# A change to a kernel

A Trainium2 kernel in Tile for eight cores. Each change is traced through the code before it is run; then its result is given, and at the end why.

## The inputs

From the reference program:

~~~python
kernel_name = 'mk_adaln_ffn_d1_seqx_r4_6d815f'
~~~

The reference program's inputs, by name, type and shape, before any split over the cores:

~~~text
x: bfloat16 [64, 64, 256]
cond_512: bfloat16 [64, 128]
L0_cond_down_project: bfloat16 [256, 64]
L0_cond_down_gamma: bfloat16 [128, 64]
L0_cond_down_beta: bfloat16 [128, 64]
L0_cond_up_project: bfloat16 [64, 256]
L0_cond_up_gamma: bfloat16 [128, 256]
L0_cond_up_beta: bfloat16 [128, 256]
L0_ffn_attn_norm_w: bfloat16 [256]
L0_ffn_ffn_norm_w: bfloat16 [256]
L0_ffn_qkv_w: bfloat16 [256, 1536]
L0_ffn_qkv_b: bfloat16 [1536]
L0_ffn_proj_w: bfloat16 [1024, 256]
L0_ffn_proj_b: bfloat16 [256]
L0_ffn_attn_sink: bfloat16 [16]
L0_ffn_gate_w: bfloat16 [256, 32]
L0_ffn_gate_b: bfloat16 [32]
L0_ffn_W_up: bfloat16 [32, 256, 512]
L0_ffn_W_down: bfloat16 [32, 256, 256]
~~~

## The kernel

This version passes the check below.

~~~python
import numpy as np
import concourse.bass as bass
from concourse import mybir
from concourse.libnrt import PhysicalAddress, get_dma_mask_from_physical, logical_to_physical_core_id
BF = mybir.dt.bfloat16
F16 = mybir.dt.float16
F32 = mybir.dt.float32
AF = mybir.ActivationFunctionType
ALU = mybir.AluOpType
AX = mybir.AxisListType
def input_shard_spec():
    ax = ("core_a", "core_b", "hbm")
    return {"x": (ax, None, None), "cond_512": (ax, None)}
def const_tables():
    pos = np.arange(64, dtype=np.float32) / 32.0
    inv = (1.0 / 150000.0 ** (np.arange(0, 64, 2, dtype=np.float32) / 64.0)).astype(np.float32)
    f = inv[:, None] * pos[None, :]
    cos = np.repeat(np.cos(f), 2, axis=0)
    sin = np.repeat(np.sin(f), 2, axis=0)
    cos = np.concatenate([cos, cos], 0)
    sin = np.concatenate([sin, sin], 0)
    rope = np.stack([cos, sin, cos / 8, sin / 8, sin / 8, -cos / 8], 1)
    ident = np.eye(128, dtype=np.float32)
    q = np.arange(128) % 64
    mask = np.where(np.arange(64)[None, :] > q[:, None], -1e30, 0.0).astype(np.float32)
    tri = (np.arange(128)[:, None] < np.arange(32)[None, :]).astype(np.float32)
    ev = np.arange(128, dtype=np.float32)[:, None]
    iota = np.broadcast_to(np.arange(128, dtype=np.float32)[None, :], (128, 128))
    return np.concatenate([ident, rope.reshape(128, 384), mask, tri, ev, iota], 1).astype(np.float32)
def bc(ap, axis, n):
    a = ap.unsqueeze(axis)
    shp = list(a.shape)
    shp[axis] = n
    return a.to_broadcast(shp)
def kernel(tc, ins, outs):
    nc = tc.nc
    E = 32
    x, cond = ins["x"], ins["cond_512"]
    L = {k[3:]: v for k, v in ins.items() if k.startswith("L0_")}
    import contextlib
    with contextlib.ExitStack() as st:
        wp = st.enter_context(tc.sbuf_pool(name="wp", bufs=1))
        bp = st.enter_context(tc.sbuf_pool(name="bp", bufs=1))
        sp = st.enter_context(tc.sbuf_pool(name="sp", bufs=2))
        pp = st.enter_context(tc.psum_pool(name="pp", bufs=3))
        cur = [0]
        nc.scalar.preload_act_table_set("natural_log_exp_and_others") if hasattr(nc.scalar, "preload_act_table_set") else nc.preload_act_table_set("natural_log_exp_and_others")
        def bank(dt=F32, shape=(128, 512), g=None):
            return pp.tile(list(shape), dt, name=f"bk{cur[0] if g is None else g}")
        def W(shape, dt, name):
            return wp.tile(list(shape), dt, name=name)
        ya = pp.tile([128, 4, 256], F32, name="ya", bufs=1)
        ones = W([128, 128], BF, "ones")
        nc.vector.memset(ones[:], 1.0)
        for _ in range(7):
            nc.tensor.matmul(ya[:, 0:2, :].rearrange("p i n -> p (i n)"), ones[:], bc(ones[:], 1, 4), start=True, stop=True, skip_group_check=True)
        x_sb = bp.tile([128, 4, 256], BF, name="x_sb")
        cond_sb = W([8, 128], BF, "cond_sb")
        ctab = W([128, 128], F32, "ctab")
        ctr = bp.tile([128, 609], F32, name="big")
        dgb = W([128, 2, 64], BF, "dgb")
        ugb = W([128, 2, 256], BF, "ugb")
        pd = W([128, 2, 64], BF, "pd")
        pu = W([128, 256], BF, "pu")
        wq = W([128, 2, 512], BF, "wq")
        wqs = bp.tile([128, 4096], BF, name="yT")
        wqv = wqs[:, 0:2048].rearrange("p (k n) -> p k n", k=2)
        qbv = W([1, 256], BF, "qbv")
        wo = W([128, 8, 256], BF, "wo")
        wg = W([128, 2, 32], BF, "wg")
        gb = W([1, 32], BF, "gb")
        wup = W([128, E, 2, 512], BF, "wup")
        wdn = W([128, E, 2, 256], BF, "wdn")
        tabs = nc.inline_tensor(const_tables(), name="ctabs")
        qkvb = L["ffn_qkv_b"]
        vr = W([24, 64], BF, "vr")
        nr = W([6, 128], BF, "nr")
        srow = W([1, 16], BF, "srow")
        nc.sync.dma_start(out=x_sb[:], in_=x[:, :, :].flatten().rearrange("(i p d) -> p i d", p=128, d=256))
        nc.scalar.dma_start(out=cond_sb[:], in_=cond[:, :])
        nc.sync.dma_start(out=ctab[:, 0:128], in_=tabs[:, 0:128])
        nc.sync.dma_start(out=ctr[:], in_=tabs[:, 128:737])
        nc.scalar.dma_start(out=dgb[:, 0, :], in_=L["cond_down_gamma"][:, :])
        nc.scalar.dma_start(out=dgb[:, 1, :], in_=L["cond_down_beta"][:, :])
        nc.scalar.dma_start(out=pd[:], in_=L["cond_down_project"][:, :].rearrange("(k p) h -> p k h", p=128))
        nc.sync.dma_start(out=ugb[:, 0, :], in_=L["cond_up_gamma"][:, :])
        nc.sync.dma_start(out=ugb[:, 1, :], in_=L["cond_up_beta"][:, :])
        nc.sync.dma_start(out=pu[0:64, :], in_=L["cond_up_project"][:, :])
        nc.sync.dma_start(out=pu[64:128, :], in_=L["cond_up_project"][:, :])
        nc.sync.dma_start(out=wqv, in_=L["ffn_qkv_w"][:, 0:1024].rearrange("(k p) n -> p k n", p=128))
        nc.sync.dma_start(out=wq[:], in_=L["ffn_qkv_w"][:, 1024:1536].rearrange("(k p) n -> p k n", p=128))
        nc.gpsimd.dma_start(out=nr[0:2, :], in_=L["ffn_attn_norm_w"][:].rearrange("(k p) -> k p", p=128))
        nc.gpsimd.dma_start(out=nr[2:4, :], in_=L["ffn_ffn_norm_w"][:].rearrange("(k p) -> k p", p=128))
        nc.gpsimd.dma_start(out=nr[4:6, :], in_=L["ffn_proj_b"][:].rearrange("(k p) -> k p", p=128))
        nc.gpsimd.dma_start(out=vr[:], in_=qkvb[:].rearrange("(r d) -> r d", d=64))
        nc.gpsimd.dma_start(out=srow[:], in_=L["ffn_attn_sink"][:].unsqueeze(0))
        nc.gpsimd.dma_start(out=qbv[:], in_=qkvb[1280:1536].unsqueeze(0))
        nc.gpsimd.dma_start(out=gb[:], in_=L["ffn_gate_b"][:].unsqueeze(0))
        wov = L["ffn_proj_w"][:, :].rearrange("(g h r d) n -> h d g r n", g=2, h=2, r=4)
        for hh in range(2):
            for g in range(2):
                nc.sync.dma_start(out=wo[hh * 64:hh * 64 + 64, g * 4:g * 4 + 4, :], in_=wov[hh][:, g])
        nc.sync.dma_start(out=wg[:], in_=L["ffn_gate_w"][:, :].rearrange("(k p) n -> p k n", p=128))
        for e in range(0, E, 4):
            nc.sync.dma_start(out=wup[:, e:e + 4].rearrange("p e k n -> p (e k) n"),
                              in_=L["ffn_W_up"][e:e + 4].rearrange("e (k p) n -> p (e k) n", p=128))
            nc.sync.dma_start(out=wdn[:, e:e + 4].rearrange("p e k n -> p (e k) n"),
                              in_=L["ffn_W_down"][e:e + 4].rearrange("e (k p) n -> p (e k) n", p=128))
        idb = W([128, 128], BF, "idb")
        idh = W([128, 128], F16, "idh")
        rope = W([128, 6, 64], F16, "rope")
        maskt = W([128, 64], BF, "maskt")
        nc.vector.tensor_copy(idb[:], ctab[:, 0:128])
        nc.gpsimd.tensor_copy(idh[:], ctab[:, 0:128])
        nc.gpsimd.tensor_copy(rope[:].rearrange("p a b -> p (a b)"), ctr[:, 0:384])
        nc.gpsimd.tensor_copy(maskt[:], ctr[:, 384:448])
        S0, S1, S2, N1, ST = 20, 17, 13, 76, 4
        SS = S1 + S2
        trib = W([32, 32], BF, "trib")
        nc.gpsimd.tensor_copy(trib[:], ctr[0:32, 448:480])
        iop = W([32, N1], F32, "iop")
        nc.gpsimd.tensor_scalar(iop[:], ctr[0:32, 481:481 + N1], 1.0, None, op0=ALU.add)
        evb = W([32, 1], BF, "evb")
        nc.gpsimd.tensor_copy(evb[:], ctr[0:32, 480:481])
        tvb = W([32, 4], BF, "tvb")
        for i in range(4):
            nc.gpsimd.memset(tvb[:, i:i + 1], float(i))
        onesf = W([128, 128], F32, "onesf")
        nc.vector.memset(onesf[:], 1.0)
        nhalf = W([128, 1], F32, "nhalf")
        nc.vector.memset(nhalf[:], -0.5)
        vrr = W([24, 64], BF, "vrr")
        v2_ = vr[:].rearrange("p (j t) -> p t j", t=2)
        r2_ = vrr[:].rearrange("p (j t) -> p t j", t=2)
        nc.gpsimd.tensor_scalar(r2_[:, 0], v2_[:, 1], -1.0, None, op0=ALU.mult)
        nc.gpsimd.tensor_copy(r2_[:, 1], v2_[:, 0])
        wkr = W([128, 2, 256], BF, "wkr")
        for k in range(2):
            src = wq[:, k, 0:256].rearrange("p (j t) -> p t j", t=2)
            dst = wkr[:, k, :].rearrange("p (j t) -> p t j", t=2)
            nc.gpsimd.tensor_scalar(dst[:, 0], src[:, 1], -1.0, None, op0=ALU.mult)
            nc.gpsimd.tensor_copy(dst[:, 1], src[:, 0])
        wqp = W([128, 2, 8, 128], BF, "wqp")
        condT = W([128, 8], BF, "condT")
        t = bank(BF, (128, 1024))
        nc.tensor.transpose(t[:, 0:8], cond_sb[:], idb[0:8, 0:8])
        nc.vector.tensor_copy(condT[:], t[:, 0:8])
        xT = W([128, 2, 512], BF, "xT")
        t = bank(BF, (128, 1024))
        for k in range(2):
            for i in range(4):
                nc.tensor.transpose(t[:, k * 512 + i * 128:k * 512 + i * 128 + 128], x_sb[:, i, k * 128:k * 128 + 128], idb[:])
        for k in range(2):
            nc.scalar.copy(xT[:, k, :], t[:, k * 512:k * 512 + 512])
        cdx = sp.tile([128, 8, 64], BF, name=f"ab{cur[0]}", bufs=2)
        nc.vector.tensor_copy(cdx[:], bc(condT[:], 2, 64))
        wd = sp.tile([128, 2, 8, 64], BF, name=f"pT{cur[0]}", bufs=1)
        dbb = sp.tile([128, 8, 64], BF, name=f"kt{cur[0]}", bufs=2)
        for hb in range(2):
            t = bank()
            t4 = t[:].rearrange("p (b two h) -> p b two h", b=4, two=2)
            for b in range(4):
                bb = hb * 4 + b
                nc.tensor.matmul(t[:, b * 128:b * 128 + 128], condT[:, bb:bb + 1].to_broadcast([128, 128]),
                                 dgb[:].rearrange("p a h -> p (a h)"), start=True, stop=True)
            nc.vector.tensor_tensor(wd[:, :, hb * 4:hb * 4 + 4, :], bc(pd[:], 2, 4), bc(t4[:, :, 0, :], 1, 2), op=ALU.mult)
            nc.scalar.copy(dbb[:, hb * 4:hb * 4 + 4, :], t4[:, :, 1, :])
        act = W([128, 4, 64], BF, "act")
        t = bank()
        for i in range(4):
            for par in range(2):
                b = 2 * i + par
                o = t[par * 64:par * 64 + 64, i * 64:i * 64 + 64]
                for n, lhs in enumerate([wd[:, 0, b, :], wd[:, 1, b, :], dbb[:, b, :], dbb[:, b, :]]):
                    nc.tensor.matmul(o, lhs, xT[:, n % 2, b * 64:b * 64 + 64], start=(n == 0), stop=(n == 3))
        nc.scalar.activation(act[:].rearrange("p i t -> p (i t)"), t[:, 0:256], AF.Relu)
        h0 = bp.tile([128, 2, 512], F32, name="h0")
        wu = sp.tile([128, 4, 256], BF, name="p20", bufs=1)
        ubb = sp.tile([128, 4, 256], BF, name="p21", bufs=1)
        for i in range(4):
            t = bank()
            nc.tensor.matmul(t[:], cdx[:, 2 * i:2 * i + 2, :].rearrange("p a h -> p (a h)"),
                             ugb[:].rearrange("p a h -> p (a h)"), start=True, stop=True)
            nc.vector.tensor_tensor(wu[:, i, :], pu[:], t[:, 0:256], op=ALU.mult)
            nc.scalar.copy(ubb[:, i, :], t[:, 256:512])
        for par in range(2):
            t = bank()
            t4 = t[:].rearrange("p (d i q) -> p d i q", d=2, i=4)
            ph = slice(par * 64, par * 64 + 64)
            for d in range(2):
                nc.tensor.matmul(t4[:, d], idb[:], xT[:, d, :].rearrange("p (i a q) -> p a i q", a=2, q=64)[:, par],
                                 start=(d == 0), stop=False, skip_group_check=True)
            for d in range(2):
                for i in range(4):
                    for lhs in (wu, ubb):
                        nc.tensor.matmul(t4[:, d, i, :], lhs[ph, i, d * 128:d * 128 + 128],
                                         act[ph, i, :], start=False, stop=True, skip_group_check=True)
            for d in range(2):
                o = h0[:, d, :].rearrange("p (i a q) -> p a i q", a=2, q=64)[:, par]
                if par == 0:
                    nc.scalar.copy(o, t4[:, d])
                else:
                    nc.vector.tensor_copy(o, t4[:, d])
        vec = W([128, 26], F32, "vec")
        t = bank(BF, (128, 1024))
        for hh in range(2):
            nc.tensor.transpose(t[hh * 64:hh * 64 + 64, 0:24], vr[:], idb[0:24, 0:24])
            nc.tensor.transpose(t[hh * 64:hh * 64 + 64, 24:48], vrr[:], idb[0:24, 0:24])
        nc.tensor.transpose(t[:, 48:54], nr[:], idb[0:6, 0:6])
        t2 = bank()
        for hh in range(2):
            nc.tensor.matmul(t2[hh * 64:hh * 64 + 64, 0:16], ones[0:1, 0:64], srow[:], start=True, stop=True)
        nc.tensor.matmul(t2[:, 16:48], ones[0:1, :], gb[:], start=True, stop=True)
        for hh in range(2):
            hs = slice(hh * 64, hh * 64 + 64)
            nc.vector.tensor_copy(vec[hs, 0:8].rearrange("p (g r) -> p g r", g=2),
                                  t[hs, 0:16].rearrange("p (g h r) -> p h g r", g=2, h=2)[:, hh])
            nc.vector.tensor_copy(vec[hs, 8:10], t[hs, 16 + hh:20:2])
            nc.vector.tensor_copy(vec[hs, 10:12], t[hs, 40 + hh:44:2])
            nc.vector.tensor_copy(vec[hs, 18:26].rearrange("p (g r) -> p g r", g=2),
                                  t2[hs, 0:16].rearrange("p (g h r) -> p h g r", g=2, h=2)[:, hh])
        nc.vector.tensor_copy(vec[:, 12:18], t[:, 48:54])
        gbb = W([128, 32], F32, "gbb")
        nc.vector.tensor_copy(gbb[:], t2[:, 16:48])
        qbf = vec[:, 0:8]
        kbf = [vec[:, 8:10], vec[:, 10:12]]
        nwf = vec[:, 12:16].rearrange("p (a k) -> p a k", a=2)
        pbf = vec[:, 16:18]
        sinkf = vec[:, 18:26]
        for k in range(2):
            for g in range(2):
                nc.vector.tensor_copy(wqp[:, k, g * 4:g * 4 + 4, :].rearrange("p r (h d) -> p r h d", h=2),
                                      wqv[:, k, g * 512:g * 512 + 512].rearrange("p (h r d) -> p r h d", h=2, r=4))
        wgs = W([128, 2, 32], F32, "wgs")
        for k in range(2):
            nc.gpsimd.tensor_scalar(wgs[:, k, :], wg[:, k, :], nwf[:, 1, k:k + 1], None, op0=ALU.mult)
        epsc = W([128, 1], F32, "epsc")
        nc.gpsimd.memset(epsc[:], 1e-5)
        rst = {}
        rtok = {}
        def rms_a(src, g, fast=True, tok=False, mid=None):
            cur[0] = g
            ts = slice(g * 256, g * 256 + 256)
            sq = sp.tile([128, 2, 256], BF, name=f"sq{g}", bufs=1)
            if False:
                nc.scalar.activation(sq[:], src[:, :, ts], AF.Square, scale=1.0 / 16)
            else:
                for k in range(2):
                    nc.scalar.activation(sq[:, k, :], src[:, k, ts], AF.Square, scale=1.0 / 16)
            t = bank()
            if fast:
                if tok:
                    for j in range(2):
                        for k in range(2):
                            nc.tensor.matmul(t[:, 256 + j:257 + j], sq[:, k, j * 128:j * 128 + 128], ones[:, 0:1], start=(k == 0), stop=(k == 1))
                    rs = rtok[g] = sp.tile([128, 2], F32, name=f"rs{g}", bufs=1)
                    nc.scalar.activation(rs[:], t[:, 256:258], AF.Ln, bias=epsc[:])
                    nc.scalar.activation(rs[:], rs[:], AF.Exp, scale=-0.5)
                    if mid:
                        mid()
                for k in range(2):
                    nc.tensor.matmul(t[:, 0:256], ones[:], sq[:, k, :], start=(k == 0), stop=(k == 1))
                rb = sp.tile([128, 256], F32, name=f"dg{g}", bufs=1)
                nc.scalar.activation(rb[:], t[:, 0:256], AF.Ln, bias=epsc[:])
                nc.scalar.activation(rb[:], rb[:], AF.Exp, scale=-0.5)
                rst[g] = rb
                return
            for j in range(2):
                for k in range(2):
                    nc.tensor.matmul(t[:, 256 + j:257 + j], sq[:, k, j * 128:j * 128 + 128], ones[:, 0:1], start=(k == 0), stop=(k == 1))
            rs = sp.tile([128, 2], F32, name=f"rs{g}", bufs=1)
            nc.vector.tensor_scalar(rs[:], t[:, 256:258], 1e-5, None, op0=ALU.add)
            nc.gpsimd.tensor_tensor(rs[:], rs[:], nhalf[:].to_broadcast([128, 2]), op=ALU.pow)
            rst[g] = rtok[g] = rs
        def rms_b(src, out, wsel, g, fast=True, eng=None, part=None):
            cur[0] = g
            ts = slice(g * 256, g * 256 + 256)
            if fast or part == 1:
                rb = rst[g]
            else:
                dg = sp.tile([128, 256], F32, name=f"dg{g}", bufs=1)
                for j in range(2):
                    nc.vector.tensor_scalar(dg[:, j * 128:j * 128 + 128], ctab[:, 0:128], rst[g][:, j:j + 1], None, op0=ALU.mult)
                rb = bank()
                for j in range(2):
                    nc.tensor.matmul(rb[:, j * 128:j * 128 + 128], onesf[:], dg[:, j * 128:j * 128 + 128], start=True, stop=True)
                rst[g] = rb
            if part == 0:
                return
            if eng is not None:
                for k in range(2):
                    eng.tensor_tensor(out[:, k, ts], xw[:, k, :], rb[:, 0:256], op=ALU.mult)
                return
            for k in range(2):
                nc.vector.scalar_tensor_tensor(out[:, k, ts], src[:, k, ts], nwf[:, wsel, k:k + 1], rb[:, 0:256], op0=ALU.mult, op1=ALU.mult)
        hT = bp.tile([128, 2, 512], F16, name="hT")
        h2 = bp.tile([128, 2, 512], F16, name="h2")
        v_sb = W([128, 4, 256], F16, "v_sb")
        kr = W([128, 2, 2, 512], F16, "kr")
        qr = bp.tile([128, 8, 2, 512], F16, name="big")
        yT = bp.tile([128, 4096], F16, name="yT")[:].rearrange("p (c t) -> p c t", c=8)
        x2 = h0
        kst, qst = {}, {}
        def k_mm(g, gp):
            cur[0] = g
            ts = slice(g * 256, g * 256 + 256)
            ab = sp.tile([128, 2, 256], F16, name=f"ab{g}", bufs=2)
            t = bank()
            for w in range(2):
                for k in range(2):
                    lhs = wq[:, k, gp * 128:gp * 128 + 128] if w == 0 else wkr[:, k, gp * 128:gp * 128 + 128]
                    nc.tensor.matmul(t[:, w * 256:w * 256 + 256], lhs, hT[:, k, ts], start=(k == 0), stop=(k == 1))
            for w in range(2):
                nc.scalar.activation(ab[:, w, :], t[:, w * 256:w * 256 + 256], AF.Identity, bias=kbf[w][:, gp:gp + 1])
            kst[g, gp] = ab
        def k_rope(g, gp):
            ts = slice(g * 256, g * 256 + 256)
            ab = kst[g, gp]
            for s in range(2):
                tt = sp.tile([128, 2, 256], F16, name=f"kt{g}", bufs=2)
                nc.vector.tensor_tensor(tt[:].rearrange("p w (b t) -> p w b t", b=4), ab[:].rearrange("p w (b t) -> p w b t", b=4),
                                        bc(rope[:, 2 + 2 * s:4 + 2 * s, :], 2, 4), op=ALU.mult)
                nc.vector.tensor_tensor(kr[:, gp, s, ts], tt[:, 0, :], tt[:, 1, :], op=ALU.add)
        def q_mm(g, c0):
            cur[0] = g
            ts = slice(g * 256, g * 256 + 256)
            t = bank()
            qa = qst[g, c0] = sp.tile([128, 2, 256], F16, name=f"qa{g}", bufs=2 + 2 * g)
            for c in (c0, c0 + 1):
                for k in range(2):
                    nc.tensor.matmul(t[:, (c - c0) * 256:(c - c0) * 256 + 256], wqp[:, k, c, :], hT[:, k, ts], start=(k == 0), stop=(k == 1))
            for c in (c0, c0 + 1):
                nc.scalar.activation(qa[:, c - c0, :], t[:, (c - c0) * 256:(c - c0) * 256 + 256], AF.Identity, bias=qbf[:, c:c + 1])
        def q_rope(g, c0):
            ts = slice(g * 256, g * 256 + 256)
            qa = qst[g, c0]
            for c in (c0, c0 + 1):
                nc.vector.tensor_tensor(qr[:, c, :, ts].rearrange("p s (b t) -> p s b t", b=4),
                                        bc(qa[:, c - c0, :].rearrange("p (b t) -> p b t", b=4), 1, 2),
                                        bc(rope[:, 0:2, :], 2, 4), op=ALU.mult)
        def vpart(g):
            cur[0] = g
            t = bank()
            for i in (2 * g, 2 * g + 1):
                o = t[:, (i % 2) * 256:(i % 2) * 256 + 256]
                for k in range(2):
                    nc.tensor.matmul(o, hT[:, k, i * 128:i * 128 + 128], wq[:, k, 256:512], start=(k == 0), stop=False)
                nc.tensor.matmul(o, ones[0:1, :], qbv[:], start=False, stop=True)
            nc.scalar.copy(v_sb[:, 2 * g:2 * g + 2, :], t[:].rearrange("p (i n) -> p i n", i=2))
        p2s = {}
        sst = {}
        def qk(b):
            cur[0] = b // 4
            if b % 2 == 0:
                p2s[b // 2] = sp.tile([128, 8, 2, 64], F16, name=f"p2{cur[0]}", bufs=1)
            S = bank(F32, (128, 8, 64))
            nc.tensor.matmul(S[:].rearrange("p c k -> p (c k)"), idb[:], bc(maskt[:], 1, 8), start=True, stop=False, skip_group_check=True)
            for c in range(8):
                for s in range(2):
                    for hh in range(2):
                        hs = slice(hh * 64, hh * 64 + 64)
                        nc.tensor.matmul(S[hs, c, :], qr[hs, c, s, b * 64:b * 64 + 64], kr[hs, c // 4, s, b * 64:b * 64 + 64],
                                         start=False, stop=True, skip_group_check=True)
            sst[b] = dict(S=S)
        def smax(*bs):
            for b in bs:
                cur[0] = b // 4
                mx = sst[b]["mx"] = sp.tile([128, 8], F32, name=f"mx{cur[0]}", bufs=3)
                nc.vector.tensor_reduce(mx[:], sst[b]["S"][:], axis=AX.X, op=ALU.max)
            for b in bs:
                cur[0] = b // 4
                mx = sst[b]["mx"]
                nc.vector.tensor_tensor(mx[:], mx[:], sinkf, op=ALU.max)
                es = sst[b]["es"] = sp.tile([128, 8], F32, name=f"es{cur[0]}", bufs=3)
                nc.gpsimd.tensor_tensor(es[:], sinkf, mx[:], op=ALU.subtract)
        def sexp(*bs):
            for b in bs:
                cur[0] = b // 4
                mx = sst[b]["mx"]
                dd = sp.tile([128, 512], F32, name=f"dd{cur[0]}", bufs=2)
                nc.vector.tensor_tensor(dd[:].rearrange("p (c k) -> p c k", c=8), sst[b]["S"][:], bc(mx[:], 2, 64), op=ALU.subtract)
                es = sst[b]["es"]
                pe = sst[b]["pe"] = sp.tile([128, 8, 64], F16, name=f"pe{cur[0]}", bufs=3 - cur[0])
                nc.scalar.activation(pe[:].rearrange("p c k -> p (c k)"), dd[:], AF.Exp)
                nc.scalar.activation(es[:], es[:], AF.Exp)
        def snorm(*bs, split=False):
            sms = []
            for b in bs:
                cur[0] = b // 4
                sm = sp.tile([128, 8], F32, name=f"sm{cur[0]}", bufs=2)
                nc.vector.tensor_reduce(sm[:], sst[b]["pe"][:], axis=AX.X, op=ALU.add)
                sms.append(sm)
            for b, sm in zip(bs, sms):
                nc.vector.tensor_tensor(sm[:], sm[:], sst[b]["es"][:], op=ALU.add)
            for b, sm in zip(bs, sms):
                nc.vector.reciprocal(sm[:], sm[:])
            for b, sm in zip(bs, sms):
                eng = nc.vector if split and b % 2 else nc.gpsimd
                eng.tensor_tensor(p2s[b // 2][:, :, b % 2, :], sst[b]["pe"][:], bc(sm[:], 2, 64), op=ALU.mult)
        pTs = {}
        def turnp(i):
            cur[0] = i // 2
            p2 = p2s[i]
            pT = pTs[i] = sp.tile([128, 8, 128], F16, name=f"pT{cur[0]}", bufs=1)
            t = bank(F16, (128, 1024))
            ts = (t, bank(F16, (128, 1024)) if i == 1 else t)
            for c in range(8):
                nc.tensor.transpose(ts[c // 4][:, c * 128:c * 128 + 128], p2[:, c].rearrange("p a k -> p (a k)"), idh[:])
            for gp in range(2):
                t = ts[gp]
                cp = nc.vector.tensor_copy if gp and i == 1 else nc.scalar.copy
                cp(pT[:, gp * 4:gp * 4 + 4].rearrange("p c t -> p (c t)"), t[:, gp * 512:gp * 512 + 512])
        def attend(i):
            cur[0] = i // 2
            pT = pTs[i]
            for par in range(2):
                yp = bank()
                y4 = yp[:].rearrange("p (g r q) -> p g r q", g=2, r=4)
                ps = slice(par * 64, par * 64 + 64)
                for gp in range(2):
                    for hh in range(2):
                        nc.tensor.matmul(y4[hh * 64:hh * 64 + 64, gp], v_sb[ps, i, (2 * gp + hh) * 64:(2 * gp + hh) * 64 + 64],
                                         pT[ps, gp * 4:gp * 4 + 4, hh * 64:hh * 64 + 64], start=True, stop=True, skip_group_check=True)
                b = 2 * i + par
                cp = nc.vector.tensor_copy if par and i == 1 else nc.scalar.copy
                cp(yT[:, :, b * 64:b * 64 + 64], yp[:].rearrange("p (c q) -> p c q", c=8))
        msk = W([128, 4, 32], BF, "msk")
        cw = W([128, 4, 32], BF, "cw")
        cT = W([32, 512], BF, "cT")
        acb = W([32, 4], BF, "acb")
        slot = W([32, 6], F32, "slot")
        sel0 = W([32, 2, S0], BF, "sel0")
        sel1 = W([32, 4, N1], BF, "sel1")
        CF = S0 + SS
        csel = W([128, CF + N1], F32, "csel")
        L1 = 2 * S0
        LF = L1 + 2 * SS
        LN = LF + 2 * N1
        lst = W([1, LN + 8], mybir.dt.int32, "lst")
        pst = {}
        def proj_mm(i, ds=(0, 1)):
            g = i // 2
            cur[0] = g
            if g not in pst:
                pst[g] = bank()
            t = pst[g]
            for d in ds:
                o = t[:, d * 256 + (i % 2) * 128:d * 256 + (i % 2) * 128 + 128]
                for c in range(8):
                    nc.tensor.matmul(o, wo[:, c, d * 128:d * 128 + 128], yT[:, c, i * 128:i * 128 + 128], start=(c == 0), stop=(c == 7))
        def proj_x2(g):
            ts = slice(g * 256, g * 256 + 256)
            t = pst[g]
            for d in range(2):
                nc.vector.scalar_tensor_tensor(x2[:, d, ts], t[:, d * 256:d * 256 + 256], pbf[:, d:d + 1], h0[:, d, ts], op0=ALU.add, op1=ALU.add)
        def residual(g):
            for i in (2 * g, 2 * g + 1):
                for d in range(2):
                    o = ya[:, i, d * 128:d * 128 + 128]
                    nc.tensor.matmul(o, x2[:, d, i * 128:i * 128 + 128], ctab[:, 0:128], start=(i % 2 == 0 and d == 0), stop=True, skip_group_check=True)
                    nc.tensor.matmul(o, xT[:, d, i * 128:i * 128 + 128], idb[:], start=False, stop=True, skip_group_check=True)
        gst = {}
        def gate_raw(g, js=(0, 1)):
            cur[0] = g
            if ("raw", g) not in gst:
                gst["raw", g] = bank()
            lg = gst["raw", g]
            for i in (2 * g + j for j in js):
                o = lg[:, (i % 2) * 32:(i % 2) * 32 + 32]
                for k in range(2):
                    nc.tensor.matmul(o, x2[:, k, i * 128:i * 128 + 128], wgs[:, k, :], start=(k == 0), stop=(k == 1))
        def gate_a(g, fill=None):
            cur[0] = g
            lg = gst["raw", g]
            lgs = sp.tile([128, 2, 32], F32, name=f"lgs{g}", bufs=1)
            m8 = sp.tile([128, 2, 8], F32, name=f"m8{g}", bufs=1)
            for j in range(2):
                nc.vector.scalar_tensor_tensor(lgs[:, j, :], lg[:, j * 32:j * 32 + 32], rtok[g][:, j:j + 1], gbb[:], op0=ALU.mult, op1=ALU.add)
            gi = slice(2 * g, 2 * g + 2)
            for j in range(2):
                nc.vector.max(m8[:, j, :], lgs[:, j, :])
            nc.vector.tensor_tensor(msk[:, gi, :], lgs[:], bc(m8[:, :, 3], 2, 32), op=ALU.is_ge)
            t = bank()
            for j in range(2):
                nc.tensor.matmul(t[0:32, j:j + 1], msk[:, 2 * g + j, :], ones[:, 0:1], start=True, stop=True)
            if fill:
                fill[0]()
            nc.vector.tensor_scalar(acb[:, gi], t[0:32, 0:2], 0.5, None, op0=ALU.is_ge)
            gd = sp.tile([128, 2, 32], F32, name=f"gd{g}", bufs=1)
            nc.vector.tensor_tensor(gd[:], lgs[:], bc(m8[:, :, 0], 2, 32), op=ALU.subtract)
            nc.scalar.activation(gd[:], gd[:], AF.Exp)
            gst[g] = gd
            if fill:
                fill[1]()
        def gate_b(g, fill=None):
            cur[0] = g
            gi = slice(2 * g, 2 * g + 2)
            rk = bank()
            a0, a1 = acb[:, 2 * g:2 * g + 1], acb[:, 2 * g + 1:2 * g + 2]
            nc.tensor.matmul(rk[0:32, 0:2], trib[:], acb[:, gi], start=True, stop=g == 1, skip_group_check=True)
            if g == 0:
                nc.tensor.matmul(rk[0:32, 1:2], ones[0:32, 0:32], a0, start=False, stop=True, skip_group_check=True)
                nc.tensor.matmul(rk[0:32, 2:3], ones[0:32, 0:32], a0, start=False, stop=True, skip_group_check=True)
                nc.tensor.matmul(rk[0:32, 2:3], ones[0:32, 0:32], a1, start=False, stop=True, skip_group_check=True)
                nc.vector.scalar_tensor_tensor(slot[:, 4:6], rk[0:32, 0:2], 1.0, acb[:, gi], op0=ALU.add, op1=ALU.mult)
                nc.vector.tensor_tensor(sel0[:], bc(iop[:, 0:S0], 1, 2), bc(slot[:, 4:6], 2, S0), op=ALU.is_equal)
                if fill:
                    fill()
                lists(sel0, [0, 1], 0, 0, S0)
                nc.vector.tensor_scalar(ov[:], rk[0:32, 2:3], -float(S0), 0.0, op0=ALU.add, op1=ALU.max)
                nc.gpsimd.tensor_scalar(slot[:, 0:2], slot[:, 4:6], -float(S0), None, op0=ALU.add)
                nc.gpsimd.tensor_scalar(ov[:], ov[:], 1.0, None, op0=ALU.add)
            else:
                nc.vector.scalar_tensor_tensor(slot[:, 2:3], rk[0:32, 0:1], ov[:], acb[:, 2:3], op0=ALU.add, op1=ALU.mult)
                nc.vector.scalar_tensor_tensor(slot[:, 3:4], rk[0:32, 1:2], 1.0, acb[:, 3:4], op0=ALU.add, op1=ALU.mult)
                nc.vector.tensor_tensor(sel1[:, 0:3, 0:S1], bc(iop[:, 0:S1], 1, 3), bc(slot[:, 0:3], 2, S1), op=ALU.is_equal)
                nc.vector.tensor_tensor(sel1[:, 3, 0:S2], iop[:, 0:S2], slot[:, 3:4].to_broadcast([32, S2]), op=ALU.is_equal)
                if fill:
                    fill()
                lists(sel1, range(3), L1, 0, S1, S2)
        def gate_c0(g):
            if ("gs", g) in gst:
                return
            gd = gst[g]
            nc.vector.tensor_tensor(gd[:], gd[:], msk[:, 2 * g:2 * g + 2, :], op=ALU.mult)
            gs = gst["gs", g] = sp.tile([128, 2], F32, name=f"gs{g}", bufs=1)
            nc.vector.tensor_reduce(gs[:], gd[:], axis=AX.X, op=ALU.add)
        def gate_c(g):
            cur[0] = g
            gi = slice(2 * g, 2 * g + 2)
            gd = gst[g]
            gate_c0(g)
            gs = gst["gs", g]
            nc.vector.reciprocal(gs[:], gs[:])
            nc.vector.tensor_tensor(cw[:, gi, :], gd[:], bc(gs[:], 2, 32), op=ALU.mult)
            t = bank(BF, (128, 1024))
            for j in range(2):
                nc.tensor.transpose(t[0:32, j * 128:j * 128 + 128], cw[:, 2 * g + j, :], idb[:])
            nc.vector.tensor_copy(cT[:, g * 256:g * 256 + 256], t[0:32, 0:256])
        def gate_d(g):
            cur[0] = g
            if g == 0:
                weights(sel0, [0, 1], 0, 0, S0)
            else:
                weights(sel1, range(3), S0, 0, S1, S2)
        ov = W([32, 1], F32, "ov")
        def lists(sel, tiles, base, lo, hi, more=0):
            m = hi - lo
            n = m + more
            t = bank()
            for q in range(2):
                for j, i in enumerate(tiles):
                    nc.tensor.matmul(t[0:1, q * n:q * n + m], evb[:] if q == 0 else tvb[:, i:i + 1], sel[:, i, lo:hi],
                                     start=(j == 0), stop=(j == len(tiles) - 1))
                if more:
                    nc.tensor.matmul(t[0:1, q * n + m:q * n + n], evb[:] if q == 0 else tvb[:, 3:4], sel[:, 3, 0:more], start=True, stop=True)
            nc.vector.tensor_copy(lst[:, base + 2 * lo:base + 2 * (lo + n)].rearrange("p (s q) -> p q s", q=2),
                                  t[0:1, 0:2 * n].rearrange("p (q s) -> p q s", q=2))
        def weights(sel, tiles, base, lo, hi, more=0):
            m = hi - lo
            n = m + more
            t = bank()
            for j, i in enumerate(tiles):
                nc.tensor.matmul(t[:, 0:m], cT[:, i * 128:i * 128 + 128], sel[:, i, lo:hi], start=(j == 0), stop=(j == len(tiles) - 1))
            if more:
                nc.tensor.matmul(t[:, m:n], cT[:, 384:512], sel[:, 3, 0:more], start=True, stop=True)
            if lo:
                nc.vector.tensor_copy(csel[:, base + lo:base + lo + n], t[:, 0:n])
            else:
                h = hi if base == 0 else ST
                nc.vector.tensor_scalar(csel[:, base:base + h], t[:, 0:h], 0.5, None, op0=ALU.mult)
                if h < n:
                    nc.vector.tensor_copy(csel[:, base + h:base + n], t[:, h:n])
        wupf = wup[:].rearrange("p e k n -> p e (k n)")
        wdnf = wdn[:].rearrange("p e k n -> p e (k n)")
        PE = mybir.EngineType.PE
        def mg():
            st_["r"] += 1
            return st_["r"] % 2 if "both" in st_ else 0
        def up_mm(ve, vt):
            ug = bank(g=mg())
            for k in range(2):
                nc.tensor.matmul(ug[:], h2[:, k, bass.ds(vt * 128, 128)], wupf[:, bass.ds(ve, 1), k * 512:k * 512 + 512].rearrange("p a n -> p (a n)"),
                                 start=(k == 0), stop=(k == 1))
            return ug
        def up(ve, vt, ccol, use_tanh, ug=None):
            if ug is None:
                ug = up_mm(ve, vt)
            if use_tanh:
                tu = sp.tile([128, 512], F32, name="dd0", bufs=2)
                nc.scalar.activation(tu[:, 0:256], ug[:, 256:512], AF.Tanh, scale=0.5)
                if use_tanh == 1:
                    nc.scalar.activation(tu[:, 256:512], ug[:, 0:256], AF.Copy, scale=ccol)
                return ug, tu
            sg = sp.tile([128, 256], BF, name="sg", bufs=2)
            nc.scalar.activation(sg[:], ug[:, 256:512], AF.Silu)
            return ug, sg
        def mix(ug, sg, ccol, use_tanh):
            hm = sp.tile([128, 256], BF, name="hm", bufs=3)
            if use_tanh:
                nc.vector.scalar_tensor_tensor(sg[:, 0:256], sg[:, 0:256], 1.0, ug[:, 256:512], op0=ALU.add, op1=ALU.mult)
                if use_tanh == 1:
                    nc.gpsimd.tensor_tensor(hm[:], sg[:, 0:256], sg[:, 256:512], op=ALU.mult)
                else:
                    nc.vector.scalar_tensor_tensor(hm[:], ug[:, 0:256], ccol, sg[:, 0:256], op0=ALU.mult, op1=ALU.mult)
            else:
                nc.vector.scalar_tensor_tensor(hm[:], ug[:, 0:256], ccol, sg[:], op0=ALU.mult, op1=ALU.mult)
            return hm
        def turn(hm):
            tp = bank(BF, (128, 1024), g=mg())
            for f in range(2):
                nc.tensor.transpose(tp[:, f * 128:f * 128 + 128], hm[:, f * 128:f * 128 + 128], idb[:])
            hT_ = sp.tile([128, 256], BF, name="hmT", bufs=3)
            nc.scalar.copy(hT_[:], tp[:, 0:256])
            return hT_
        def down(ve, vt, hT_):
            for f in range(2):
                nc.tensor.matmul(ya[:, bass.ds(vt, 1), :].rearrange("p a n -> p (a n)"), hT_[:, f * 128:f * 128 + 128],
                                 wdnf[:, bass.ds(ve, 1), f * 256:f * 256 + 256].rearrange("p a n -> p (a n)"),
                                 start=False, stop=True, skip_group_check=True)
        def load(a, n):
            v = nc.values_load_multi_w_load_instructions(lst[0:1, a:a + 2 * n] if isinstance(a, int) else lst[0:1, bass.ds(a, 2 * n)], engines=(PE,), min_val=0, max_val=E - 1,
                                                         skip_runtime_bounds_check_because="an index by construction")[1]
            return [(v[2 * j], nc.s_assert_within(v[2 * j + 1], 0, 3, skip_runtime_bounds_check_because="an index by construction")) for j in range(n)]
        st_ = dict(vals=[], ug={}, hm={}, ht={}, s=0, r=0, pre={})
        NT = S0 + SS
        def form(j):
            return 0 if j >= S0 + ST else 1 if j < 9 else 2
        def moe(n):
            for _ in range(n):
                s = st_["s"]
                vals, ug, hm, ht = st_["vals"], st_["ug"], st_["hm"], st_["ht"]
                if s < S0 and s % 5 == 0 and s:
                    vals += load(2 * s, 5)
                elif S0 <= s < NT and (s - S0) % 6 == 0:
                    vals += load(L1 + 2 * (s - S0), 6)
                dp = lambda j: 3 if form(j) else 2
                for j in sorted(hm):
                    if j + dp(j) <= s:
                        ht[j] = turn(hm.pop(j))
                if s == S0 + ST:
                    nc.scalar.preload_act_table_set("silu_and_others") if hasattr(nc.scalar, "preload_act_table_set") else nc.preload_act_table_set("silu_and_others")
                if s < NT:
                    ug[s] = up(*vals[s], csel[:, s:s + 1], form(s), st_["pre"].pop(s, None))
                if 1 <= s < NT + 1:
                    hm[s - 1] = mix(*ug.pop(s - 1), csel[:, s - 1:s], form(s - 1))
                for j in sorted(ht):
                    if j + dp(j) + 1 <= s:
                        down(*vals[j], ht.pop(j))
                st_["s"] += 1
        def warm(n):
            for _ in range(n):
                nc.tensor.matmul(ya[:, 0:2, :].rearrange("p i n -> p (i n)"), idb[:], bc(idb[:], 1, 4), start=True, stop=True, skip_group_check=True)
        def fill(n):
            t = bank(g=1)
            for _ in range(n):
                nc.tensor.matmul(t[:], idb[:], bc(idb[:], 1, 4), start=True, stop=True, skip_group_check=True)
        order = st.enter_context(contextlib.ExitStack())
        order.enter_context(tc.manual_schedule())
        rms_a(h0, 0)
        warm(2)
        rms_b(h0, hT, 0, 0)
        k_mm(0, 0)
        q_mm(0, 0)
        k_mm(0, 1)
        q_mm(0, 2)
        k_rope(0, 0)
        q_rope(0, 0)
        rms_a(h0, 1)
        k_rope(0, 1)
        q_rope(0, 2)
        q_mm(0, 4)
        q_mm(0, 6)
        rms_b(h0, hT, 0, 1)
        q_rope(0, 4)
        q_rope(0, 6)
        vpart(0)
        warm(2)
        qk(0)
        qk(1)
        k_mm(1, 0)
        k_mm(1, 1)
        smax(0, 1)
        sexp(0, 1)
        qk(2)
        q_mm(1, 0)
        qk(3)
        smax(2, 3)
        q_mm(1, 2)
        q_mm(1, 4)
        snorm(0, 1)
        q_mm(1, 6)
        vpart(1)
        sexp(2, 3)
        warm(5)
        snorm(2, 3, split=True)
        turnp(0)
        k_rope(1, 0)
        warm(4)
        attend(0)
        warm(1)
        turnp(1)
        k_rope(1, 1)
        proj_mm(0, (0,))
        attend(1)
        q_rope(1, 0)
        q_rope(1, 2)
        proj_mm(0, (1,))
        proj_mm(1)
        proj_x2(0)
        gate_raw(0, (0,))
        xw = sp.tile([128, 2, 256], F32, name="pT0", bufs=1)
        for k in range(2):
            nc.gpsimd.tensor_scalar(xw[:, k, :], x2[:, k, 0:256], nwf[:, 1, k:k + 1], None, op0=ALU.mult)
        rms_a(x2, 0, tok=True, mid=lambda: gate_raw(0, (1,)))
        q_rope(1, 4)
        warm(3)
        gate_a(0)
        nc.scalar.preload_act_table_set("exp_and_others") if hasattr(nc.scalar, "preload_act_table_set") else nc.preload_act_table_set("exp_and_others")
        rms_b(x2, h2, 1, 0, eng=nc.gpsimd)
        gate_b(0, lambda: (warm(1), gate_c0(0)))
        warm(1)
        st_["vals"] += load(0, 1)
        st_["pre"][0] = up_mm(*st_["vals"][0])
        gate_c(0)
        st_["vals"] += load(2, 4)
        q_rope(1, 6)
        qk(4)
        gate_d(0)
        smax(4)
        moe(1)
        qk(5)
        sexp(4)
        moe(1)
        smax(5)
        qk(6)
        sexp(5)
        residual(0)
        moe(1)
        smax(6)
        snorm(4, 5, split=True)
        moe(1)
        qk(7)
        sexp(6)
        moe(1)
        smax(7)
        turnp(2)
        moe(1)
        sexp(7)
        attend(2)
        moe(1)
        snorm(6, 7, split=True)
        moe(1)
        proj_mm(2)
        moe(1)
        turnp(3)
        moe(1)
        attend(3)
        moe(2)
        proj_mm(3)
        proj_x2(1)
        gate_raw(1)
        rms_a(x2, 1, False)
        residual(1)
        moe(1)
        gate_a(1, (lambda: rms_b(x2, h2, 1, 1, False, part=0), lambda: rms_b(x2, h2, 1, 1, False, part=1)))
        fill(2)
        moe(1)
        gate_b(1, lambda: gate_c0(1))
        fill(1)
        moe(1)
        fill(1)
        gate_c(1)
        moe(1)
        gate_d(1)
        st_["both"] = True
        every = bp.tile([128, 7 * 1024], BF, name="big")
        parts = (every[:, 0:7 * 768].rearrange("p (r i d) -> p r i d", r=7, i=3), every[:, 7 * 768:7 * 1024].rearrange("p (r i d) -> p r i d", r=7, i=1))
        ob = bp.tile([128, 4, 256], BF, name="x_sb")
        out_v = outs[0][:, :, :].flatten().rearrange("(r i p d) -> p r i d", r=8, i=4, p=128)
        cc = st.enter_context(tc.collective(replica_groups=[list(range(8))], shared_outs=[every[:]], sems=2))
        def send(c, tiles):
            n = len(tiles)
            t0 = tiles[0]
            for arm in tc.SwitchCoreId([mybir.EngineType.Pool, mybir.EngineType.SP], n=128):
                r = arm.logical % 8
                root = arm.logical - r
                def phys(q):
                    return logical_to_physical_core_id(root + q, arm.node_id_4)
                def mask(q):
                    return get_dma_mask_from_physical(phys(q), phys(0))
                if r:
                    pa = PhysicalAddress.from_phys(phys(0), node_id=arm.node_id_4)
                    cc.remote_dma(parts[c][:, r - 1].rearrange("p i d -> p (i d)"), ob[:, t0:t0 + n, :].rearrange("p i d -> p (i d)"),
                                  remote_sem=cc.sems[c], pid=pa.pnc, routing_id=pa.rid, dma_engine_mask=mask(r))
                else:
                    if c == 0:
                        cc.wait_entry_barrier(synchronizes=[every[:]])
                    cc.wait_inc(cc.sems[c], sum(bin(mask(q)).count("1") for q in range(1, 8)), acquire=[parts[c]])
                    nc.sync.dma_start(out=out_v[:, 0, t0:t0 + n], in_=ob[:, t0:t0 + n, :])
                    for i in range(n):
                        nc.sync.dma_start(out=out_v[:, 1:8, t0 + i], in_=parts[c][:, :, i])
        def rest(count, first, tiles, cap):
            with tc.If(count > first):
                k = len(tiles)
                a = tiles[0]
                nc.vector.tensor_tensor(sel1[:, a:a + k, first:cap], bc(iop[:, first:cap], 1, k), bc(slot[:, a:a + k], 2, cap - first), op=ALU.is_equal)
                lists(sel1, tiles, LF, first, cap)
                weights(sel1, tiles, CF, first, cap)
                with tc.For_i(first, count, 1) as s:
                    ve, vt = load(s * 2 + LF, 1)[0]
                    c1 = csel[:, bass.ds(s + CF, 1)]
                    down(ve, vt, turn(mix(*up(ve, vt, c1, False), c1, False)))
        moe(S0 + 1 - st_["s"])
        t = bank()
        for i in range(3):
            nc.tensor.matmul(t[0:1, 0:1], acb[:, i:i + 1], ones[0:32, 0:1], start=(i == 0), stop=(i == 2))
        nc.tensor.matmul(t[0:1, 1:2], acb[:, 3:4], ones[0:32, 0:1], start=True, stop=True)
        nc.vector.tensor_scalar(lst[:, LN:LN + 1], t[0:1, 0:1], -float(S0), 0.0, op0=ALU.add, op1=ALU.max)
        nc.vector.tensor_copy(lst[:, LN + 1:LN + 2], t[0:1, 1:2])
        moe(3)
        n012, n3 = (nc.values_load(lst[0:1, LN + j:LN + j + 1], min_val=0, max_val=m, skip_runtime_bounds_check_because="a count of flags") for j, m in ((0, N1), (1, 32)))
        moe(S0 + S1 + 3 - st_["s"])
        rest(n012, S1, [0, 1, 2], N1)
        nc.vector.tensor_copy(ob[:, 0, :], ya[:, 0, :])
        moe(1)
        nc.vector.tensor_copy(ob[:, 1, :], ya[:, 1, :])
        moe(1)
        nc.vector.tensor_copy(ob[:, 2, :], ya[:, 2, :])
        send(0, [0, 1, 2])
        moe(NT + 3 - st_["s"])
        rest(n3, S2, [3], 32)
        nc.vector.tensor_copy(ob[:, 3, 0:128], ya[:, 3, 0:128])
        nc.scalar.copy(ob[:, 3, 128:256], ya[:, 3, 128:256])
        send(1, [3])
        order.close()
~~~

## The check

Each version is built for the chip and then run in the instruction-level simulator with its race detector on. The run must end, and the outputs must be finite and agree with the reference within bounds. A version can fail by a data race, a semaphore race, a deadlock, NaN or inf, wrong values, a read of memory that it has not written, or a refusal by the build. The simulator fills memory that was never written with NaN and refuses most reads of bytes that still belong to an earlier tile. Tile gives a tile its slot at its first write; tiles of one tag take their slots in the order in which the code first writes them, while other ready work may be reordered; a deadlock over slots is found when the kernel is built. The race detector takes semaphore waits and drains, with what follows from them, as order. Queue order serves between TensorE's matmuls and transposes, except in the row-tile case below; on another engine it does not order a compute instruction's write after an earlier compute instruction's read, whatever the distance. It also counts as data races, when nothing orders them, two engines on one PSUM bank and 32-partition quadrant, reads included; two matmuls from different row tiles of one tiling mode into one bank and quadrant; and two Pool instructions in which different Q7 cores both read or both write the same 16 partitions, the cores being counted from each operand's start partition. A wait on an engine's compute instruction covers its earlier compute instructions. Most reads of SBUF or PSUM bytes last written under another tensor's name are refused, padding included.

## Change 1, to the kernel above

~~~diff
--- before.py
+++ after.py
@@ -564,13 +564,7 @@
                 nc.tensor.matmul(t[:, 0:m], cT[:, i * 128:i * 128 + 128], sel[:, i, lo:hi], start=(j == 0), stop=(j == len(tiles) - 1))
             if more:
                 nc.tensor.matmul(t[:, m:n], cT[:, 384:512], sel[:, 3, 0:more], start=True, stop=True)
-            if lo:
-                nc.vector.tensor_copy(csel[:, base + lo:base + lo + n], t[:, 0:n])
-            else:
-                h = hi if base == 0 else ST
-                nc.vector.tensor_scalar(csel[:, base:base + h], t[:, 0:h], 0.5, None, op0=ALU.mult)
-                if h < n:
-                    nc.vector.tensor_copy(csel[:, base + h:base + n], t[:, h:n])
+            nc.vector.tensor_scalar(csel[:, base + lo:base + lo + n], t[:, 0:n], 0.5, None, op0=ALU.mult)
         wupf = wup[:].rearrange("p e k n -> p e (k n)")
         wdnf = wdn[:].rearrange("p e k n -> p e (k n)")
         PE = mybir.EngineType.PE
@@ -625,7 +619,7 @@
         st_ = dict(vals=[], ug={}, hm={}, ht={}, s=0, r=0, pre={})
         NT = S0 + SS
         def form(j):
-            return 0 if j >= S0 + ST else 1 if j < 9 else 2
+            return 1 if j < 7 else 2
         def moe(n):
             for _ in range(n):
                 s = st_["s"]
@@ -638,8 +632,6 @@
                 for j in sorted(hm):
                     if j + dp(j) <= s:
                         ht[j] = turn(hm.pop(j))
-                if s == S0 + ST:
-                    nc.scalar.preload_act_table_set("silu_and_others") if hasattr(nc.scalar, "preload_act_table_set") else nc.preload_act_table_set("silu_and_others")
                 if s < NT:
                     ug[s] = up(*vals[s], csel[:, s:s + 1], form(s), st_["pre"].pop(s, None))
                 if 1 <= s < NT + 1:
@@ -810,7 +802,7 @@
                 with tc.For_i(first, count, 1) as s:
                     ve, vt = load(s * 2 + LF, 1)[0]
                     c1 = csel[:, bass.ds(s + CF, 1)]
-                    down(ve, vt, turn(mix(*up(ve, vt, c1, False), c1, False)))
+                    down(ve, vt, turn(mix(*up(ve, vt, c1, 2), c1, 2)))
         moe(S0 + 1 - st_["s"])
         t = bank()
         for i in range(3):
~~~

### Trace

1. Hunks in order.
   - `weights`: the three-way write of `csel` becomes one VectorE `tensor_scalar` by 0.5 over `base + lo : base + lo + n`. It touches `csel` and the same PSUM bank `t`.
   - `form(j)`: now `1 if j < 7 else 2`, never 0. It touches tags `dd0`, `sg` and `hm`, the engine of the product, and through `dp` the pipeline depth.
   - `moe`: the load of `silu_and_others` at s = 24 goes.
   - `rest`: `up` and `mix` get 2 in place of False.

2. Is the scale right for every slot? With form 1 or 2, `mix` forms (tanh(g/2)+1)·g, which is 2·g·sigmoid(g). The factor 0.5 must therefore be in `csel`.
   - `weights(sel0, [0, 1], 0, 0, S0)` writes columns 0..19.
   - `weights(sel1, range(3), S0, 0, S1, S2)` has m = 17, n = 30 and writes 20..49.
   - `rest` writes `CF + first` onward, CF = 50.

   All are halved and all readers now use the tanh path. The arithmetic agrees.

3. Are operands legal in the new paths? The first `scalar_tensor_tensor` reads `sg` (SBUF) and `ug[:, 256:512]` (PSUM). The second reads `ug[:, 0:256]` and `sg`. Each has one PSUM tensor, within the limit in the Trainium skill's PSUM page. `ccol` is a [128,1] fp32 column, in the loop too, as before. Form 1 keeps its GpSimd product on SBUF only: `sg[:, 0:256]` and `sg[:, 256:512]`, the upper half written by ScalarE when `use_tanh == 1`. For j = 7, 8 that upper half is no longer written, and form 2 does not read it.

4. Is Tanh available without the removed load? `exp_and_others` is preloaded before the MoE, and the Trainium skill's ScalarE page lists tanh in that set. Silu is no longer called anywhere, so nothing needs the dropped set.

5. Slots of the tags. `tu` takes `dd0`, bufs=2: at step s, `up(s)` writes while `tu` of s-1 is live, then `mix(s-1)` reads it. At the first `rest`, one `tu` (slot 39) is live and the loop body takes the other. For `hm`, bufs=3: at step s, `turn(s-3)` comes first, then `mix(s-1)` writes, leaving s-2 and s-1 live. At the first `rest`, 37 and 38 are live and the loop takes the third. `hmT` has 36 live plus the loop's one. No slot cycle arises. PSUM tags are unchanged in number: `ya` two banks, and three each for `bk0` and `bk1`.

6. What does `dp` now give? `dp = lambda j: 3 if form(j) else 2` is 3 for every j. Before, slots 24..49 had 2. So slot j is now mixed at step j+1, turned at j+3 and sent down at j+4, by `if j + dp(j) + 1 <= s`. The late slots have moved by one step. Do the fixed step counts still cover them?

7. First fixed count: `moe(S0 + S1 + 3 - st_["s"])` ends when s = 40, so the last step run is 39. Slot 36, the last of the group for tiles 0 to 2, needs step 40. It was done at 39 before. Then `ob[:, 0, :]` is copied from `ya[:, 0, :]`, and `moe(1)` runs step 40 after that. Can slot 36 belong to token tile 0? `rk` places tile 0's active experts at ranks 1..a0 with a0 at most 32, and slot 36 is rank 37. It is tile 1, tile 2 or empty. An empty slot has weight 0. The copy of `ob[:, 1, :]` follows step 40, and that of `ob[:, 2, :]` follows step 41. So this boundary closes by the rank bound, and Tile orders the write of `ya` behind the copy.

8. Second fixed count: `moe(NT + 3 - st_["s"])`, NT = 20 + 30 = 50, ends with s = 53, so the last step run is 52. Slots by hand:
   - Slot 47: turn at 50, down at 51.
   - Slot 48: turn at 51, down at 52.
   - Slot 49: mixed at step 50 (`1 <= s < NT + 1`), turned at 52 (49 + 3 <= 52), and down asks 49 + 4 <= 52, which is false.

   No `moe` call follows: `rest(n3, S2, [3], 32)`, the copies of `ob[:, 3, ...]` and `send(1, [3])` end the kernel. The `down` of slot 49 is never emitted; `ht[49]` is left in the dictionary with its `hmT` tile written and unread. With the former depth of 2, 49 + 3 = 52 held and it ran.

9. What does slot 49 hold? Slots 37..49 are `sel1[:, 3, 0:S2]`, the first 13 active experts of token tile 3. Slot 49 is the thirteenth. Does `rest` recover it? It selects `first:cap` with first = S2 = 13, so zero-based positions 13 and up, and only if n3 > 13. Position 12 is recovered by nobody. On any core where tile 3 has at least 13 active experts, one expert's contribution is absent from `ob[:, 3, :]` for all its tokens.

10. Does that happen with the inputs? The counts are not on the page. Tile 3 has 128 tokens choosing four of 32 experts, eight cores each have such a tile, and the static budget of 13 is close to the 37 for the other three tiles. At an average of 512/13, about 39 choices fall to one expert. A static thirteenth slot that no core fills is possible but less likely. If it is empty everywhere, its weight is 0 and the loss is harmless. How loose the bounds are is not shown either.

11. Registers and order: at the first `rest`, pairs 36..43 are held, eight, below the ten held at each load of six. Nothing else is affected: every remaining engine pair is linked through tiles that Tile tracks.

12. Weighing. The scale, operands, table, slots and first boundary close. The one fault found is certain in the emitted program: slot 49 is computed, transposed and dropped. It yields finite output with one expert missing in token tile 3 wherever that tile has 13 or more active experts. No race, hang or unwritten read was found. The forecast is wrong values, with a real chance of passing if the thirteenth slot stays empty or its part falls within the bounds.

Verdict before the run: it gives wrong values (chance of passing: 36 in 100).

### Result

The version deadlocked.

~~~text
concourse.bass_interp.DeadlockException: Deadlock detected!
Tile bk1_2100 (needed by I-2098, BassTileConditionalBlock from kernel.py::796) is waiting for a slot of tag 'bk1' (without tag= or offset=, a tile's tag is its name) of pool 'pp' (bufs=3); only 1 of that tag's slots is held (by bk1_2088), but this control-flow block can't start until as many are free as its body uses.
If the tiles on a line above must be live at the same time, raise bufs= for their tag or give some of them another tag.
Core 0, ins I-2145, InstTensorCopy from kernel.py::817 deadlocked waiting for instruction I-2144, InstMatmult from kernel.py::612 to complete in instruction I-2145
Core 0, ins I-2145, InstTensorCopy from kernel.py::817 deadlocked waiting for instruction I-2098, BassTileConditionalBlock from kernel.py::796 to start in instruction I-2145
Core 0, ins I-2147, InstMatmult from kernel.py::606 deadlocked waiting for instruction I-2098, BassTileConditionalBlock from kernel.py::796 to start in instruction I-2147
Core 0, ins I-2147, InstMatmult from kernel.py::606 deadlocked waiting for instruction I-2131, InstMatmult from kernel.py::577 to start in instruction I-2147
Core 0, ins I-2148, InstMatmult from kernel.py::606 deadlocked waiting for instruction I-2131, InstMatmult from kernel.py::577 to start in instruction I-2148
Core 0, ins I-2148, InstMatmult from kernel.py::606 deadlocked waiting for instruction I-2147, InstMatmult from kernel.py::606 to start in instruction I-2148
Core 0, ins I-2150, InstTensorCopy from kernel.py::608 deadlocked waiting for instruction I-2147, InstMatmult from kernel.py::606 to complete in instruction I-2150
Core 0, ins I-2150, InstTensorCopy from kernel.py::608 deadlocked waiting for instruction I-2148, InstMatmult from kernel.py::606 to complete in instruction I-2150
Core 0, ins I-2150, InstTensorCopy from kernel.py::608 deadlocked waiting for instruction I-2142, InstTensorCopy from kernel.py::608 to start in instruction I-2150
[cut]
~~~

## Trying a fix

The message says that the block of the first `rest` (its `If`; line 817 is the `ob[:, 0, :]` copy after it) needs more `bk1` slots than the two left beside bk1_2088. Its body writes three: one each in `lists` and `weights` (`cur[0]` is 1), and one of the pair that `mg` alternates. At step 39, `up` makes the 40th `up` call. With depth 3 throughout, 37 turns precede it: r = 77, odd, so `ug[39]` is in `bk1`, and its `mix` follows the block. Formerly 38 turns gave 78, hence `bk0`. The changed `form` set this off through `dp`; step 6 saw the depth but missed the tag. A repair must restore depth 2 from slot 24. Doing so in `dp` keeps the tanh path and also emits slot 49's `down` at step 52.

~~~diff
--- before.py
+++ after.py
@@ -629,5 +629,5 @@
                 elif S0 <= s < NT and (s - S0) % 6 == 0:
                     vals += load(L1 + 2 * (s - S0), 6)
-                dp = lambda j: 3 if form(j) else 2
+                dp = lambda j: 2 if j >= S0 + ST else 3
                 for j in sorted(hm):
                     if j + dp(j) <= s:
~~~

The parity and step counts return to those of the passing kernel: `ug[39]` is in `bk0`, of which the body takes one, and slots 36 and 49 go down at steps 39 and 52. The remaining risk is `dd0`: at the first `rest` one tile is live and the body takes the other of two. `hm` and `hmT` hold no more than before. The halved weights match the tanh form everywhere, so a hidden second fault seems unlikely. Chance of passing: 90 in 100.

The patched version passed the check.

The run confirms that restoring the shorter depth from slot 24 lets the kernel build and pass; the patched version was not run on a chip. It cures the fault for the check and keeps the tanh path and the halved weights. It gives up only the extra step of depth for the late slots. Its build also bears out the `dd0` count, since a shortage of those slots at the block would have stopped it. The bank choice in `mg` is another place to mend, so the "must" above was too strong; a mend there alone would still leave slot 49 without its `down`.

## Why change 1 failed

The deciding rule is in the message: a control-flow block starts only when as many slots of a tag are free as its body uses for tiles first written in it. Before the change, slots 23 and 24 were both turned at step 26, and that double turn kept the waiting `ug[39]` out of `bk1`. The protection is by parity alone. For slot 49 the rule is that its last step must fall inside the final `moe` call.

On a chip. The build stops while the instructions are being ordered, so no program exists and nothing reaches a chip.

The trace in hindsight. Step 5 went wrong at "No slot cycle arises". Its "PSUM tags are unchanged in number" is true, but it took an equal number of slots for an equal assignment, and never counted `st_["r"]`. Step 6 had the depth in hand but followed only the count of steps. That a block reserves its slots at its start is in the message only, but `ug[39]` plainly outlives a block that is issued before its `mix`.

The fault of steps 8 and 9 stands in the failing version's code. The build stopped first, so its effect on values was not run. The patched version does not have it, because 49 + 3 = 52. Because of the deadlock, step 11's "Nothing else is affected" and step 12's claim that the slots close were false. The forecast of wrong values missed too: the deadlock, which step 12 did not find, came first. Its "It yields finite output" was false of this version, which never ran.

To carry over. When a change alters the number or order of calls to an alternating bank selector, as a changed wait in a pipeline does, recount the selector up to each control-flow block. Add the tiles still live across the block, other than those its body itself uses, to all the slots of each tag that its body uses, and compare the sum with that tag's `bufs`.
